# A change to a kernel

A Trainium2 kernel in raw Bass. Each change is traced through the code before it is run; then its result is given, and at the end why.

## The inputs

The reference program's inputs, by name, type and shape:

~~~text
x: float32 [16, 256, 128]
ctx_768: float32 [16, 64, 96]
mask_1x1xSxS2_bk0: bool [1, 1, 256, 64]
g_xattn: float32 [4]
g_ffn: float32 [4]
L0_xattn_Wq: float32 [128, 512]
L0_xattn_Wk: float32 [96, 512]
L0_xattn_Wv: float32 [96, 512]
L0_xattn_Wo: float32 [512, 128]
L0_xattn_bo: float32 [128]
L0_ffn_gate_w: float32 [8, 128]
L0_ffn_down_w: float32 [8, 64, 128]
L0_ffn_down_b: float32 [8, 64]
L0_ffn_up_w: float32 [8, 128, 64]
L0_ffn_up_b: float32 [8, 128]
L1_xattn_wq: float32 [128, 128]
L1_xattn_bq: float32 [128]
L1_xattn_wk: float32 [96, 128]
L1_xattn_bk: float32 [128]
L1_xattn_wv: float32 [96, 128]
L1_xattn_bv: float32 [128]
L1_xattn_wo: float32 [128, 128]
L1_xattn_bo: float32 [128]
L1_ffn_router_w: float32 [128, 8]
L1_ffn_router_b: float32 [8]
L1_ffn_we_gate: float32 [8, 128, 128]
L1_ffn_we_up: float32 [8, 128, 128]
L1_ffn_we_down: float32 [8, 128, 128]
L2_xattn_Wq: float32 [128, 1024]
L2_xattn_Wk: float32 [96, 1024]
L2_xattn_Wv: float32 [96, 1024]
L2_xattn_Wo: float32 [1024, 128]
L2_xattn_bo: float32 [128]
L2_ffn_gate_w: float32 [8, 128]
L2_ffn_gate_bias: float32 [8]
L2_ffn_w1: float32 [8, 128, 128]
L2_ffn_w3: float32 [8, 128, 128]
L2_ffn_w2: float32 [8, 128, 128]
L2_ffn_sw1: float32 [256, 128]
L2_ffn_sw3: float32 [256, 128]
L2_ffn_sw2: float32 [128, 256]
L3_xattn_ln_gamma: float32 [128]
L3_xattn_ln_beta: float32 [128]
L3_xattn_Wq: float32 [128, 1024]
L3_xattn_Wkv: float32 [96, 2048]
L3_xattn_Wo: float32 [1024, 128]
L3_xattn_bo: float32 [128]
L3_ffn_clip_x: float32 [1]
L3_ffn_clip_down: float32 [1]
L3_ffn_w_gate: float32 [352, 128]
L3_ffn_w_up: float32 [352, 128]
L3_ffn_w_down: float32 [128, 352]
~~~

## The kernel

This version passes the check below. Parts that the changes do not touch are left out, as marked.

~~~python
from contextlib import ExitStack
import concourse.bass as bass
from concourse import mybir
F32 = mybir.dt.float32
BF16 = mybir.dt.bfloat16
F32R = mybir.dt.float32r
U8 = mybir.dt.uint8
ALU = mybir.AluOpType
ACT = mybir.ActivationFunctionType
AX = mybir.AxisListType
ds = bass.ds
P = 128
BATCHES = 16
SEQ = 256
D = 128
KEYS = 64
DC = 96
TILES = BATCHES * SEQ // P
BANK = 512
GROUPS = TILES // 4
EPS = 1e-5
EXPERTS = 8
UP0 = 2 * EXPERTS * P
MAGIC = 12582912.0
QMAX = 127.0
NEG = -1e30
BIG = 3e38
# ... lines 28 to 41 left out
ATTN = []
for _l, (_heads, _dh, _rows) in enumerate([(8, 64, DC), (16, 8, DC + 1), (16, 64, DC), (16, 64, DC)]):
    ATTN.append(Layer(_l, _heads, _dh, _rows, ATTN[:]))
FIRST, LAST = -5, 36
OPENING = (-5, -4, -3)
OPENING_EXPERT = {0: -5, 2: -4, 4: -3}
class Signals:
    def __init__(self, sem):
# ... lines 50 to 59 left out
        self.f3_loaded = sem("f3_loaded")
        self.consts_made = sem("consts_made")
        self.consts2 = sem("consts2")
        self.tg_made = sem("tg_made")
# ... lines 64 to 71 left out
        self.n_evac = sem("n_evac")
# ... lines 73 to 171 left out
def opening(step):
    for t in OPENING:
        step(t, t % 4, t // 4)
def beside(step, t, between):
    step(t, t % 4, t // 4, between)
def steps(eng, step):
    for t in range(OPENING[-1] + 1, 4):
        step(t, t % 4, t // 4)
    with eng.Fori(1, 6) as i:
        for r in range(4):
            step(4 * i + r, r, i)
    for t in range(24, LAST):
        step(t, t % 4, t // 4)
def is_tile(n):
    return not isinstance(n, int) or 0 <= n < TILES
def is_pair(n):
    return not isinstance(n, int) or 0 <= n < BATCHES // 2
def is_batch(b):
    return not isinstance(b, int) or 0 <= b < BATCHES
def done(eng, sem, n):
    if not isinstance(n, int) or n >= 0:
        eng.wait_ge(sem, n + 1)
def link(eng, sm, count):
    def step_done(ins):
        count[0] += 1
        ins.then_inc(sm, 1)
        eng.wait_ge(sm, count[0])
    return step_done
def flamingo_program(nc, io):
    with ExitStack() as ctx:
        def sb(name, shape, dt=F32):
            return ctx.enter_context(nc.sbuf_tensor(name, shape, dt))
        def ps(name, shape, dt=F32):
            return ctx.enter_context(nc.psum_tensor(name, shape, dt))
        def sem(name):
            return ctx.enter_context(nc.semaphore(name))
        S = [ps("S0", [P, 1024]), ps("S1", [P, 1024])]
        PT = ps("PT", [P, 1024])
        GV = ps("GV", [P, BANK])
        OX = ps("OX", [P, BANK])
        halves = lambda t: (t[:, 0:BANK], t[:, BANK:2 * BANK])
        m_banks = [halves(PT), halves(S[0])]
        n_banks = [(GV[:, :], OX[:, :]), halves(S[1])]
        def wT_bank(c):
            return halves(S[1 - c // 2 % 2])[c % 2]
# ... lines 217 to 221 left out
        G = arena[:, 4096:8192].rearrange("p (n c) -> p n c", n=4)
        V = arena[:, 8192:10240].rearrange("p (n c) -> p n c", n=2)
# ... lines 224 to 230 left out
        M = sb("M", [P, 16, D])
        N = sb("N", [P, 16, D])
        ctx_b = sb("ctx_b", [P, 2, KEYS])
        ident = sb("ident", [P, P])
        ident_bf = sb("ident_bf", [P, P], BF16)
        ones = sb("ones", [P, P])
        neg_half = sb("neg_half", [P, 1])
        eps = sb("eps", [P, 1])
# ... lines 239 to 339 left out
            def load(dst, src, sm):
                sp.dma_start(dst, src).then_inc(sm, 16)
# ... lines 342 to 404 left out
        W_LOADS = [64, 160, 224, 288]
        @block.gpsimd
        def _(pool):
            pool.memset(ident[:, :], 0.0).then_inc(s.consts_made, 1)
            pool.memset(ones[:, :], 1.0).then_inc(s.consts_made, 1)
            pool.memset(neg_half[:, :], -0.5).then_inc(s.consts_made, 1)
            pool.memset(eps[:, :], EPS).then_inc(s.consts_made, 1)
            pool.memset(magic[:, :], MAGIC).then_inc(s.consts_made, 1)
            pool.memset(neg_magic[:, :], -MAGIC).then_inc(s.consts_made, 1)
            pool.memset(hmask[:, :], 1.0).then_inc(s.consts_made, 1)
            pool.memset(q_in[:, :, :, :], 0.0).then_inc(s.consts_made, 1)
            pool.iota(rev[:, :], pattern=[[-1, 8]], base=8, channel_multiplier=0,
                      allow_small_or_imprecise_dtypes=True).then_inc(s.consts_made, 1)
            pool.wait_ge(s.consts_made, 9)
            pool.affine_select(out=ident[:, :], in_=ident[:, :], compare_op=ALU.not_equal, fill=1.0, base=0,
                               pattern=[[-1, P]], channel_multiplier=1).then_inc(s.consts2, 1)
# ... lines 421 to 426 left out
            def attention(a):
                steps_of_layer = sum(TILES * (1 if b.l != 3 else 6) for b in ATTN[:a.l])
                per = 6 if a.l == 3 else 1
                def step(t, r, i, between=None):
                    T = a.tile0 + t
                    b = 2 * i + (r + 3) // 2
                    if r % 2 == 1 and is_batch(b):
                        par = ((r + 3) // 2) % 2
                        done(pool, s.v_done, a.fill0 + a.halves * (b - 2) + a.halves - 1)
                        pool.tensor_copy(ctx_b[0:DC + 1, par, :], ctxT[0:DC + 1, ds(b * KEYS, KEYS)]).then_inc(s.ctx_b_done, 1)
                    n = t + 4
                    if is_tile(n):
                        j = r
                        done(pool, s.mv_done, a.tile0 + n)
                        pool.tensor_tensor(rstd[:, j, 0:1], mv[:, j, 1:2], eps[:, :], ALU.add).then_inc(s.rstd_step, 1)
                        pool.wait_ge(s.rstd_step, steps_of_layer + per * n + 1)
                        if a.l != 3:
                            pool.tensor_tensor(rstd[:, j, 1:2], rstd[:, j, 0:1], neg_half[:, :], ALU.pow).then_inc(s.rstd_done, 1)
                        else:
                            pool.tensor_tensor(rstd[:, j, 2:3], rstd[:, j, 0:1], neg_half[:, :], ALU.pow).then_inc(s.rstd_step, 1)
                            pool.wait_ge(s.rstd_step, steps_of_layer + per * n + 2)
                            pool.tensor_tensor(rstd[:, j, 3:4], mv[:, j, 1:2], rstd[:, j, 2:3], ALU.mult).then_inc(s.rstd_step, 1)
                            pool.wait_ge(s.rstd_step, steps_of_layer + per * n + 3)
                            pool.tensor_tensor(rstd[:, j, 3:4], rstd[:, j, 3:4], rstd[:, j, 2:3], ALU.mult).then_inc(s.rstd_step, 1)
                            pool.wait_ge(s.rstd_step, steps_of_layer + per * n + 4)
                            pool.tensor_tensor(rstd[:, j, 3:4], rstd[:, j, 3:4], eps[:, :], ALU.add).then_inc(s.rstd_step, 1)
                            pool.wait_ge(s.rstd_step, steps_of_layer + per * n + 5)
                            pool.tensor_tensor(rstd[:, j, 3:4], rstd[:, j, 3:4], neg_half[:, :], ALU.pow).then_inc(s.rstd_step, 1)
                            pool.wait_ge(s.rstd_step, steps_of_layer + per * n + 6)
                            pool.tensor_tensor(rstd[:, j, 1:2], rstd[:, j, 2:3], rstd[:, j, 3:4], ALU.mult).then_inc(s.rstd_done, 1)
                    n, q = t - 1, (r + 3) % 4
                    if is_tile(n):
                        done(pool, s.mv2_done, a.tile0 + n)
                        pool.tensor_tensor(rstd2[:, q, 0:1], mv2[:, q, 1:2], eps[:, :], ALU.add).then_inc(s.rstd2_step, 1)
                        pool.wait_ge(s.rstd2_step, a.tile0 + n + 1)
                        pool.tensor_tensor(rstd2[:, q, 1:2], rstd2[:, q, 0:1], neg_half[:, :], ALU.pow).then_inc(s.rstd2_done, 1)
                    n = t + 1
                    if is_tile(n):
                        done(pool, s.zinv_done, a.tile0 + n)
                        pr = probs[:, (r + 1) % 4, 0:a.H * KEYS].rearrange("p (h k) -> p h k", h=a.H)
                        z = zinv[:, (r + 1) % 2, 0:a.H].unsqueeze(2).to_broadcast([P, a.H, KEYS])
                        pool.tensor_tensor(pr, pr, z, ALU.mult).then_inc(s.probs_done, 1)
                    b = 2 * i + (r + 4) // 2
                    if a.l == 1 and r % 2 == 0 and is_batch(b):
                        par = ((r + 4) // 2) % 2
                        done(pool, s.scores_done, a.tile0 + 2 * b - 3)
                        src = kT[:, ds(b * KEYS, KEYS)].unsqueeze(1).to_broadcast([P, 16, KEYS])
                        msk = hmask[:, :].unsqueeze(2).to_broadcast([P, 16, KEYS])
                        pool.tensor_tensor(G[:, par, :].rearrange("p (h k) -> p h k", h=16), src, msk,
                                           ALU.mult).then_inc(s.kbd_made, 1)
                return step
            def split(high, low, src, sm, n):
                pool.tensor_copy(high, src).then_inc(sm, 1)
                pool.wait_ge(sm, n + 1)
                pool.tensor_tensor(low, src, high.bitcast(F32), ALU.subtract).then_inc(sm, 1)
            def split_tokens(l, g, par):
                split(xh[:, par, :].rearrange("p a t -> p (a t)"), xl[:, par, :].rearrange("p a t -> p (a t)"),
                      xnT[:, ds(g * BANK, BANK)], s.x_split, 2 * (GROUPS * l + g))
            def moe_splits(l):
                E, K0 = ffn_tiles[l], k0[l]
                pool.wait_ge(s.xnT_copied, TILES * l)
                for g in range(2):
                    split_tokens(l, g, slice(g, g + 1))
                with pool.Fori(2, GROUPS) as g:
                    pool.wait_ge(s.gu_done, E * g + (K0 - E))
                    split_tokens(l, g, ds(g % 2, 1))
# ... lines 493 to 538 left out
            def over_partitions(n):
                pool.wait_ge(s.amax_done, n + 1)
                pool.partition_all_reduce(gmax[:, n:n + 1], amax1[:, n:n + 1], P, bass.bass_isa.ReduceOp.max).then_inc(s.gmax_done, 1)
# ... lines 542 to 547 left out
            def add_y(g, r):
                done(pool, s.y_mul, g)
                pool.tensor_tensor(x[:, ds(4 * g, 4), :], y[:, r, :, :], x[:, ds(4 * g, 4), :], ALU.add).then_inc(s.y_done, 1)
# ... lines 551 to 556 left out
        def _(act):
# ... lines 558 to 560 left out
            def gates():
                act.wait_ge(s.gates_loaded, GATES)
                act.activation(tg[:, :], gates_in[:, :], ACT.Tanh).then_inc(s.tg_made, 1)
                act.activation(sig[:, :], clip_in[:, :], ACT.Exp, scale=-1.0).then_inc(s.sig_exp, 1)
                act.wait_ge(s.tg_made, 1)
            def prep(a, between=None):
                K = a.K
                for c in range(a.wchunks):
                    n = a.prep0 + c
                    act.wait_ge(s.wt_done, n + 1)
                    act.activation(wT[:, c, 0:P + 2 * K], wT_bank(c)[:, 0:P + 2 * K], ACT.Copy).then_inc(s.wt_evac, 1)
                if between:
                    between()
                if a.small:
                    for q in range(2):
                        act.wait_ge(s.kT_done, q + 1)
                        act.activation(kT[:, BANK * q:BANK * q + BANK], S[0][:, BANK * q:BANK * q + BANK], ACT.Copy).then_inc(s.m_evac, 1)
                for q in range(a.H // 8):
                    for out, banks, sm, func, scale in ((M, m_banks[q], s.m_evac, ACT.Copy, a.scale),
                                                        (N, n_banks[q], s.n_evac, ACT.Identity, tg[0:K, a.l:a.l + 1])):
                        if out is M and a.small:
                            continue
                        act.wait_ge(s.m_done if out is M else s.mn_done, (a.md0 if out is M else a.mn0) + q + 1)
                        by_parity = out[0:K, 8 * q:8 * q + 8, :].rearrange("p (c e) d -> p e c d", e=2)
                        for e in range(2):
                            ins = act.activation(by_parity[:, e, :, :], banks[e][0:K, :].rearrange("p (c d) -> p c d", d=D), func, scale=scale)
                        ins.then_inc(sm, 1)
            def attention(a):
                routed, rt0 = a.l in (1, 2), TILES * (a.l - 1)
                def step(t, r, i, between=None):
# ... lines 591 to 596 left out
                    if is_tile(n):
# ... lines 598 to 602 left out
                        if a.l == 3:
                            act.activation(dst, OX[:, 0:P], ACT.Identity, scale=ln_g[:, :], bias=ln_b[:, :]).then_inc(s.xT_evac, 1)
                        else:
                            act.activation(dst, OX[:, 0:P], ACT.Copy).then_inc(s.xT_evac, 1)
                    n = t - 3
                    if is_tile(n):
                        done(act, s.xT2_done, a.tile0 + n)
                        dst = xn2T[:, (r + 1) % 2, :] if routed else xnT[:, ds(n * P, P)]
                        act.activation(dst, OX[:, P:2 * P], ACT.Copy, accum_out=token_sum[:, ds(n, 1)] if a.l == 0 else None).then_inc(s.xT2_evac, 1)
                    if routed and is_tile(t - 4):
                        done(act, s.router_done, rt0 + t - 4)
                        act.activation(lg[:, ds(t - 4, 1), :].rearrange("p a e -> p (a e)"), OX[:, 3 * P:3 * P + 8],
                                       ACT.Copy).then_inc(s.router_evac, 1)
                    def filled(k):
# ... lines 617 to 663 left out
            act.wait_ge(s.f0_logits, 1)
            act.activation(lg[0:16, 0, :], OX[0:16, 0:8], ACT.Copy, scale=1.0 / SEQ).then_inc(s.f0_lg, 1)
            act.wait_ge(s.route_step, ROUTE["exp0_ready"])
            act.activation(ra[0:16, 0, :], lg[0:16, 1, :], ACT.Exp).then_inc(s.f0_exp, 1)
            prep(ATTN[1])
            act.wait_ge(s.f0_router_T, 1)
            act.activation(w0T[:, :], OX[0:8, 0:BATCHES], ACT.Copy).then_inc(s.f0_T_evac, 1)
            act.wait_ge(s.f0_cols, 1)
            act.activation(w0col[:, :, :].rearrange("p j b -> p (j b)"), GV[:, 0:64], ACT.Copy).then_inc(s.f0_T_evac, 1)
            act.wait_ge(s.f0_loaded, 64)
            def gelu(g, r):
                for j in range(4):
                    done(act, s.up0_done, 4 * g + j)
                    if j == 0:
                        done(act, s.down0_done, g - 2)
                    act.activation(h0[:, r, j, :], S[j // 2][:, BANK * (j % 2):BANK * (j % 2) + BANK], ACT.Gelu,
                                   bias=db_col[:, j:j + 1]).then_inc(s.act0_done, 1)
# ... lines 681 to 687 left out
                def one(k, e):
                    done(act, s.gu_done, k)
                    done(act, s.hid_done, k - 2)
                    act.activation(silu[:, e % 2, :], S[0][:, BANK * (e % 2):BANK * (e % 2) + BANK], ACT.Silu).then_inc(s.silu_done, 1)
# ... lines 692 to 707 left out
            def second_exp():
                act.wait_ge(s.route_step, ROUTE["exp1_ready"])
                act.activation(r2[:, :], r1[:, :], ACT.Exp).then_inc(s.route_exp, 1)
# ... lines 711 to 731 left out
            def gate3(g):
                act.activation(xnT[:, ds(g * BANK, BANK)], xnT[:, ds(g * BANK, BANK)], ACT.Identity,
                               scale=sx[:, 1:2], bias=magic[:, :]).then_inc(s.x_scaled, 1)
            def integers_x(g):
                if isinstance(g, int) and g < 2:
                    act.wait_ge(s.x01_clamped, g + 1)
                else:
                    done(act, s.xq_clamped, g - 2)
                act.activation(xq[:, ds(g, 1), :].rearrange("p a t -> p (a t)"), xnT[:, ds(g * BANK, BANK)], ACT.Identity,
                               bias=neg_magic[:, :]).then_inc(s.xq_made, 1)
            def silu_of(g, c):
                done(act, s.gu3_done, 3 * g + c)
                done(act, s.h3_done, 3 * (g - 1) + c)
                src = S[0][:, BANK * c:BANK * c + BANK] if c < 2 else PT[:, 0:BANK]
                act.activation(silu3[:, c, :], src, ACT.Silu, scale=gscale[:, c:c + 1]).then_inc(s.silu3_done, 1)
            def group3(g):
                for c in range(3):
                    silu_of(g, c)
                if not isinstance(g, int) or g + 3 < GROUPS:
                    gate3(g + 3)
                if not isinstance(g, int) or g + 2 < GROUPS:
                    integers_x(g + 2)
# ... lines 754 to 763 left out
            def scale_h2(g):
                hv = hid3[:, 2, g * BANK:(g + 1) * BANK]
                act.activation(hv, hv, ACT.Identity, scale=sx[:, 3:4], bias=magic[:, :]).then_inc(s.h2_scaled, 1)
            def integers_h(g):
                done(act, s.h_scaled, g)
                done(act, s.h2_scaled, g)
                done(act, s.down3_done, g - 2)
                act.activation(hq[:, g % 2, :, :], hid3[:, :, g * BANK:(g + 1) * BANK], ACT.Identity, bias=neg_magic[:, :]).then_inc(s.hq_made, 1)
# ... lines 772 to 778 left out
        def _(dve):
            dve.memset(ctxT[DC:P, :], 1.0).then_inc(s.ctx_ones, 1)
            def prep(a):
                if a.l:
                    dve.wait_ge(s.add_row_made, 2 * a.l)
                dve.tensor_scalar(add_row[:, :], bo_in[:, a.l, :], tg[:, a.l:a.l + 1], 1.0 / a.H, ALU.mult, ALU.mult).then_inc(s.add_row_made, 1)
                dve.wait_ge(s.add_row_made, 2 * a.l + 1)
                row = N[DC:DC + 1, 0:a.H, :]
                bias = add_row[DC:DC + 1, :].unsqueeze(1).to_broadcast([1, a.H, D])
                if a.small:
                    dve.wait_ge(s.n_evac, a.mn0 + a.H // 8)
                    dve.tensor_tensor(row, row, bias, ALU.add).then_inc(s.add_row_made, 1)
                else:
                    dve.tensor_copy(row, bias).then_inc(s.add_row_made, 1)
            def attention(a):
                H = a.H
                W = H * KEYS
                def tokens(n):
                    return x[:, ds(n, 1), :].rearrange("p a d -> p (a d)")
                def step(t, r, i, between=None):
                    if is_tile(t - 1):
                        T, xt = a.tile0 + t - 1, tokens(t - 1)
                        dve.wait_ge(s.out_done, T + 1)
                        if a.l == 3:
                            dve.scalar_tensor_tensor(out=xt, in0=OX[:, 2 * P:3 * P], scalar=mask_row[:, (r + 1) % 2:(r + 1) % 2 + 1], in1=xt,
                                                     op0=ALU.add, op1=ALU.add).then_inc(s.x_done, 1)
                        else:
                            dve.tensor_tensor(xt, OX[:, 2 * P:3 * P], xt, ALU.add).then_inc(s.x_done, 1)
                    if is_tile(t + 4):
                        dve.bn_stats(stats[:, r, :], tokens(t + 4)).then_inc(s.stats_done, 1)
# ... lines 809 to 853 left out
                    if is_tile(n):
                        T = a.tile0 + n
# ... lines 856 to 876 left out
            def at(name):
                assert ROUTE[name] == route_count[0], (name, route_count[0])
# ... lines 879 to 928 left out
            def scale0(g, r):
                for j in range(4):
                    done(dve, s.act0_done, 4 * g + j)
                    for q in range(2):
                        hv = h0[:, r, j, 256 * q:256 * q + 256]
                        ins = dve.tensor_scalar(hv, hv, w0col[:, j, ds(2 * g + q, 1)], None, ALU.mult)
                    ins.then_inc(s.gated0_done, 1)
            def add0(g, r):
                done(dve, s.down0_done, g)
                xg = x[:, ds(4 * g, 4), :].rearrange("p t d -> p (t d)")
                dve.tensor_tensor(xg, PT[:, BANK * r:BANK * r + BANK], xg, ALU.add).then_inc(s.x0_done, 1)
            scale0(0, 0)
            scale0(1, 1)
            add0(0, 0)
            prep(ATTN[1])
            dve.wait_ge(s.f3_loaded, 80)
            dve.wait_ge(s.sig_exp, 1)
            q = link(dve, s.q_step, [0])
            q(dve.tensor_reduce(q_max[:, 0:6], q_in[:, 0:2, :, :].rearrange("p a c d -> p (a c) d"), AX.X, ALU.max, apply_absolute_value=True))
            q(dve.tensor_reduce(q_max[:, 6:7], q_in[:, 2, :, :].rearrange("p c d -> p (c d)"), AX.X, ALU.max, apply_absolute_value=True))
            for n in (2, 5):
                q(dve.memset(q_max[96:P, n:n + 1], 1.0))
            q(dve.tensor_scalar(q_max[:, 0:7], q_max[:, 0:7], 1.0 / QMAX, None, ALU.mult))
            q(dve.reciprocal(q_inv[:, 0:7], q_max[:, 0:7]))
            q(dve.tensor_scalar(row_d[:, :], ident[:, :], q_max[:, 6:7], tg[:, 7:8], ALU.mult, ALU.mult))
            q(dve.tensor_scalar(sig[:, :], sig[:, :], 1.0, None, ALU.add))
            q(dve.reciprocal(sig[:, :], sig[:, :]))
            q(dve.tensor_scalar(sig[:, :], sig[:, :], 1.0 / QMAX, None, ALU.mult))
            with dve.Fori(1, 4) as i:
                scale0(2 * i, 0)
                add0(2 * i - 1, 1)
                scale0(2 * i + 1, 1)
                add0(2 * i, 0)
            step1 = attention(ATTN[1])
            opening(step1)
            add0(GROUPS - 1, 1)
            dve.wait_ge(s.x0_done, GROUPS)
            steps(dve, step1)
            def bct(v):
                return v.unsqueeze(2).to_broadcast([P, TILES, 8])
            def moe(l, step):
                E, K0 = ffn_tiles[l], k0[l]
                def product(k, e):
                    done(dve, s.silu_done, k)
                    done(dve, s.down_done, k - 2)
                    dve.tensor_tensor(hid[:, e % 2, :], S[1][:, BANK * (e % 2):BANK * (e % 2) + BANK], silu[:, e % 2, :],
                                      ALU.mult).then_inc(s.hid_done, 1)
                def gather(k, g, e):
                    done(dve, s.down_done, k)
                    done(dve, s.acc_done, k - 1)
                    for q in range(4):
                        xt = x[:, ds(4 * g + q, 1), :].rearrange("p a d -> p (a d)")
                        ins = dve.scalar_tensor_tensor(
                            out=xt, in0=PT[:, BANK * (e % 2) + P * q:BANK * (e % 2) + P * q + P],
                            scalar=gate[:, ds(4 * g + q, 1), e:e + 1].rearrange("p a b -> p (a b)"), in1=xt,
                            op0=ALU.mult, op1=ALU.add)
                    ins.then_inc(s.acc_done, 1)
                product(K0, 0)
                for e in range(E):
                    product(K0 + e + 1, (e + 1) % E)
                    gather(K0 + e, 0, e)
                with dve.Fori(1, GROUPS - 1) as g:
                    for e in range(E):
                        product(E * g + (K0 + e + 1), (e + 1) % E)
                        gather(E * g + (K0 + e), g, e)
                g = GROUPS - 1
                dve.wait_ge(s.acc_done, K0 + E * g)
                for e in range(E):
                    def product_gather():
                        if e + 1 < E:
                            product(K0 + E * g + e + 1, e + 1)
                        gather(K0 + E * g + e, g, e)
                    if e in OPENING_EXPERT:
                        beside(step, OPENING_EXPERT[e], product_gather)
                    else:
                        product_gather()
                dve.wait_ge(s.acc_done, K0 + E * GROUPS)
            dve.wait_ge(s.router_evac, TILES)
            route(dve.tensor_tensor(lg[:, :, :], lg[:, :, :],
                                    router_b[:, :].unsqueeze(1).to_broadcast([P, TILES, 8]), ALU.add))
            top2(TILES, P, lg[:, :, :], ra[:, :, :], rb[:, :, :], oh1[:, :, :], oh2[:, :, :], m1[:, :], m2[:, :], r1[:, :])
            route(dve.tensor_tensor(r1[:, :], m2[:, :], m1[:, :], ALU.subtract))
            at("exp1_ready")
            dve.wait_ge(s.route_exp, 1)
            route(dve.tensor_scalar(r1[:, :], r2[:, :], 1.0, None, ALU.add))
            route(dve.reciprocal(m1[:, :], r1[:, :]))
            route(dve.tensor_tensor(m2[:, :], r2[:, :], m1[:, :], ALU.mult))
            route(dve.tensor_tensor(ra[:, :, :], oh1[:, :, :], bct(m1[:, :]), ALU.mult))
            route(dve.tensor_tensor(rb[:, :, :], oh2[:, :, :], bct(m2[:, :]), ALU.mult))
            route(dve.tensor_tensor(ra[:, :, :], ra[:, :, :], rb[:, :, :], ALU.add))
            route(dve.tensor_scalar(gate[:, :, 0:8], ra[:, :, :], tg[:, 5:6], None, ALU.mult))
            prep(ATTN[2])
            step2 = attention(ATTN[2])
            moe(1, step2)
            steps(dve, step2)
            dve.wait_ge(s.router_evac, 2 * TILES)
            route(dve.tensor_reduce(m1[:, :], lg[:, :, :], AX.X, ALU.max))
            route(dve.tensor_tensor(lg[:, :, :], lg[:, :, :], bct(m1[:, :]), ALU.subtract))
            at("exp2_ready")
            for q in range(5):
                dve.wait_ge(s.w2_evac, q + 1)
                dve.tensor_tensor(w_low[:, BANK * q:BANK * q + BANK], S[0][:, BANK * (q % 2):BANK * (q % 2) + BANK],
                                  w_high[:, BANK * q:BANK * q + BANK].bitcast(F32), ALU.subtract).then_inc(s.w2_low, 1)
            dve.wait_ge(s.route_exp, 2)
            route(dve.tensor_reduce(r1[:, :], ra[:, :, :], AX.X, ALU.add))
            route(dve.reciprocal(r2[:, :], r1[:, :]))
            route(dve.tensor_tensor(gate[:, :, 0:8], ra[:, :, :], bct(r2[:, :]), ALU.mult))
            route(dve.tensor_tensor(lg[:, :, :], gate[:, :, 0:8], gbias[:, :].unsqueeze(1).to_broadcast([P, TILES, 8]), ALU.add))
            top2(TILES, P, lg[:, :, :], ra[:, :, :], rb[:, :, :], oh1[:, :, :], oh2[:, :, :], m1[:, :], m2[:, :], r1[:, :])
            route(dve.tensor_tensor(oh1[:, :, :], oh1[:, :, :], oh2[:, :, :], ALU.add))
            route(dve.tensor_tensor(oh2[:, :, :], gate[:, :, 0:8], oh1[:, :, :], ALU.mult))
            route(dve.tensor_scalar(gate[:, :, 0:8], oh2[:, :, :], tg[:, 6:7], None, ALU.mult))
            route(dve.tensor_copy(gate[:, :, 8:10], tg[:, 6:7].unsqueeze(1).to_broadcast([P, TILES, 2])))
            prep(ATTN[3])
            step3 = attention(ATTN[3])
            moe(2, step3)
            steps(dve, step3)
            q3 = link(dve, s.q3_step, [0])
            dve.wait_ge(s.xT2_evac, 4 * TILES)
            dve.wait_ge(s.amax_x_done, TILES)
            dve.tensor_reduce(amax1[:, 0:1], amax_x[:, :], AX.X, ALU.max).then_inc(s.amax_done, 1)
            dve.wait_ge(s.gmax_done, 1)
            q3(dve.tensor_tensor(sx[:, 0:1], gmax[:, 0:1], sig[:, 0:1], ALU.mult))
            q3(dve.reciprocal(sx[:, 1:2], sx[:, 0:1]))
            q3(dve.tensor_scalar(gscale[:, :], q_max[:, 0:6], sx[:, 0:1], None, ALU.mult))
            assert Q3["x_scale"] == 3
            def clamp(g):
                xg = xnT[:, g * BANK:(g + 1) * BANK]
                done(dve, s.x_scaled, g)
                dve.tensor_scalar(xg, xg, MAGIC + QMAX, MAGIC - QMAX - 1.0, ALU.min, ALU.max).then_inc(s.x01_clamped, 1)
            def product(g, c):
                done(dve, s.silu3_done, 3 * g + c)
                src = S[1][:, BANK * c:BANK * c + BANK] if c < 2 else PT[:, BANK:2 * BANK]
                dve.scalar_tensor_tensor(out=hid3[:, c, ds(g * BANK, BANK)], in0=src, scalar=gscale[:, 3 + c:4 + c],
                                         in1=silu3[:, c, :], op0=ALU.mult, op1=ALU.mult).then_inc(s.h3_done, 1)
            def maximum(g):
                done(dve, s.h3_done, 3 * g + 2)
                dve.tensor_reduce(amax[:, ds(g, 1)], hid3[:, :, ds(g * BANK, BANK)], AX.XY, ALU.max, apply_absolute_value=True).then_inc(s.q3_step, 1)
            clamp(0)
            clamp(1)
            for c in range(3):
                product(0, c)
            with dve.Fori(1, GROUPS) as g:
                product(g, 0)
                maximum(g - 1)
                product(g, 1)
                product(g, 2)
            maximum(GROUPS - 1)
            dve.wait_ge(s.q3_step, 3 + GROUPS)
            dve.tensor_reduce(amax1[:, 1:2], amax[:, 0:GROUPS], AX.X, ALU.max).then_inc(s.amax_done, 1)
            dve.wait_ge(s.gmax_done, 2)
            q3 = link(dve, s.q3_step, [3 + GROUPS])
            q3(dve.tensor_tensor(sx[:, 2:3], gmax[:, 1:2], sig[:, 1:2], ALU.mult))
            q3(dve.reciprocal(sx[:, 3:4], sx[:, 2:3]))
            assert Q3["h_scale"] == 3 + GROUPS + 2
            dve.wait_ge(s.q_evac, 4)
            q3(dve.tensor_scalar(row_scale[:, :], row_scale[:, :], sx[:, 2:3], None, ALU.mult))
            def scale_h(g):
                hv = hid3[:, 0:2, g * BANK:(g + 1) * BANK]
                dve.tensor_scalar(hv, hv, sx[:, 3:4], MAGIC, ALU.mult, ALU.add).then_inc(s.h_scaled, 1)
            def clamp_h(g):
                hv = hq[:, g % 2, :, :]
                done(dve, s.hq_made, g)
                dve.tensor_scalar(hv, hv, QMAX, -QMAX - 1.0, ALU.min, ALU.max).then_inc(s.h_clamped, 1)
            def scale_y(g):
                r = g % 2
                done(dve, s.down3_done, g)
                done(dve, s.y_done, g - 2)
                dve.tensor_tensor(y[:, r, :, :], PT[:, BANK * r:BANK * r + BANK].rearrange("p (t d) -> p t d", d=D),
                                  row_scale[:, :].unsqueeze(1).to_broadcast([P, 4, D]), ALU.mult).then_inc(s.y_mul, 1)
            scale_h(0)
            for g in range(-2, GROUPS):
                if g + 3 < GROUPS:
                    scale_h(g + 3)
                if g >= 0:
                    scale_y(g)
                if g + 2 < GROUPS:
                    clamp_h(g + 2)
        @block.tensor
        def _(pe):
            def mm(out, lhsT, rhs, start=True, stop=True):
                return pe.matmul(out, lhsT, rhs, start=start, stop=stop)
            pe.wait_ge(s.consts2, 4)
            pe.wait_ge(s.ctx_loaded, 16)
            for n in range(8):
                ins = pe.transpose(S[0][0:DC, P * n:P * n + P], ctx_in[:, n, :], ident[:, :])
                if n % 4 == 3:
                    ins.then_inc(s.ctxT_done, 1)
            def prep(a):
                K = a.K
                pe.wait_ge(s.attn_w_loaded, W_LOADS[a.l])
                if a.l == 0:
                    pe.wait_ge(s.ctxT_evac, 2)
                for c in range(a.wchunks):
                    if c >= 4:
                        pe.wait_ge(s.wt_evac, a.prep0 + c - 3)
                    if c == 2 and a.l == 3:
                        pe.wait_ge(s.w2_evac, 8)
                        pe.wait_ge(s.w2_low, 5)
                    o = wT_bank(c)
                    pe.transpose(o[:, 0:P], wq_in[:, c * P:c * P + P], ident[:, :])
                    pe.transpose(o[:, P:P + K], wk_in[0:K, c * P:c * P + P], ident[0:K, 0:K])
                    pe.transpose(o[:, P + K:P + 2 * K], wv_in[0:K, c * P:c * P + P], ident[0:K, 0:K]).then_inc(s.wt_done, 1)
                pe.wait_ge(s.wt_evac, a.prep0 + min(a.wchunks, 4))
                if a.small:
                    for q in range(2):
                        mm(S[0][:, BANK * q:BANK * q + BANK], wk_in[0:K, 0:P], ctxT[0:K, BANK * q:BANK * q + BANK]).then_inc(s.kT_done, 1)
                    pe.wait_ge(s.kvm_made, 1)
                for q in range(a.H // 8):
                    heads = [(h, slice(P * (h // 2 % 4), P * (h // 2 % 4) + P), slice(64 * (h % 2), 64 * (h % 2) + 64))
                             for h in range(8 * q, 8 * q + 8)]
                    if q == 1:
                        pe.wait_ge(s.wt_evac, a.prep0 + a.wchunks)
                    if not a.small:
                        for h, cols, rows in heads:
                            ins = mm(m_banks[q][h % 2][0:K, cols], wT[rows, h // 2, P:P + K], wT[rows, h // 2, 0:P])
                        ins.then_inc(s.m_done, 1)
                    for h, cols, rows in heads:
                        if a.small:
                            ins = mm(n_banks[q][h % 2][0:K, cols], kvm[:, h, :], wo_in[:, 0:P])
                        else:
                            c = h // 2
                            ins = mm(n_banks[q][h % 2][0:K, cols], wT[rows, c, P + K:P + 2 * K], wo_in[rows, c * P:c * P + P])
                    ins.then_inc(s.mn_done, 1)
                pe.wait_ge(s.m_evac, a.mn0 + a.H // 8)
                pe.wait_ge(s.n_evac, a.mn0 + a.H // 8)
            def attention(a):
                H, K = a.H, a.K
                routed, rt0 = a.l in (1, 2), TILES * (a.l - 1)
                def step(t, r, i, between=None):
                    n = t + 2
                    if is_tile(n):
                        T, p = a.tile0 + n, r % 2
                        gb = 2 * i + (r + 2) // 2
                        pe.wait_ge(s.xT_evac, T + 1)
                        done(pe, s.sub_done, T - 2)
                        if a.small:
                            pe.wait_ge(s.q1_evac, n + 1)
                            pe.wait_ge(s.kbd_made, gb + 1)
                        else:
                            pair = i + (r + 2) // 4
                            pe.wait_ge(s.g_evac, a.gfill0 + 2 * a.halves * pair + 2 * a.halves)
                            gs = ds(2 * (pair % 2) + ((r + 2) // 2) % 2, 1)
                        for k in range(a.halves):
                            o = S[p][:, BANK * k:BANK * k + BANK]
                            cols = slice(BANK * k, BANK * k + BANK)
                            if a.small:
                                ins = mm(o, qT[:, p, :], G[:, ((r + 2) // 2) % 2, cols])
                            else:
                                ins = mm(o, xT[:, p, :], G[:, gs, cols].rearrange("p a c -> p (a c)"), stop=a.l != 3)
                            if a.l == 3:
                                ins = mm(o.rearrange("p (h k) -> p h k", h=8), ident_bf[:, :],
                                         mask_add[:, p, :].unsqueeze(1).to_broadcast([P, 8, KEYS]), start=False)
                        ins.then_inc(s.scores_done, 1)
                    if is_tile(t + 3) or is_tile(t - 3) or (routed and is_tile(t - 4)):
                        if isinstance(t, int):
                            done(pe, s.x_done, a.tile0 + min(t - 1, TILES - 1))
                            if not is_tile(t - 1):
                                done(pe, s.xT_evac, a.tile0 + min(t + 2, TILES - 1))
                                done(pe, s.xT2_evac, a.tile0 + max(min(t - 4, TILES - 1), -1))
                                if routed:
                                    done(pe, s.router_evac, rt0 + max(t - 5, -1))
                        else:
                            pe.wait_ge(s.x_done, a.tile0 + t)
                    if routed and is_tile(t - 4):
                        pe.wait_ge(s.xT2_evac, a.tile0 + t - 3)
                        if a.l == 1:
                            pe.wait_ge(s.f1_loaded, 64)
                        mm(OX[:, 3 * P:3 * P + 8], xn2T[:, r % 2, :], router_w[:, :] if a.l == 1 else gwT[:, 1, :]).then_inc(s.router_done, 1)
                    if is_tile(t + 3):
                        pe.wait_ge(s.xn_done, a.tile0 + t + 4)
                        pe.transpose(OX[:, 0:P], xn[:, (r + 3) % 2, :], ident[:, :]).then_inc(s.xT_done, 1)
                    if is_tile(t - 3):
                        pe.wait_ge(s.xn2_done, a.tile0 + t - 2)
                        pe.transpose(OX[:, P:2 * P], xn2[:, (r + 1) % 2, :], ident[:, :]).then_inc(s.xT2_done, 1)
                    def fill(k):
                        if r % 2 == 1:
                            pair, kk = i + (r + 5) // 4, k + (a.halves if r == 1 else 0)
                            if a.small or not is_pair(pair):
                                return
                            if k == 0:
                                done(pe, s.v_evac, a.fill0 + a.halves * (2 * i + (r + 3) // 2) - 1)
                                if isinstance(t, int) and t == FIRST + 2:
                                    done(pe, s.g_evac, a.gfill0 + kk - 1)
                                if a.l == 0:
                                    pe.wait_ge(s.ctxT_evac, 2)
                            else:
                                done(pe, s.g_evac, a.gfill0 + 2 * a.halves * pair + kk - 1)
                            for h in range(4):
                                ins = mm(GV[:, P * h:P * h + P], M[0:K, 4 * kk + h, :], ctxT[0:K, ds(pair * P, P)])
                            ins.then_inc(s.g_done, 1)
                        else:
                            b = 2 * i + (r + 2) // 2
                            if not is_batch(b):
                                return
                            par = ((r + 2) // 2) % 2
                            if k == 0:
                                pe.wait_ge(s.ctx_b_done, BATCHES * a.l + b + 1)
                                m = b + 1 if not isinstance(b, int) else min(b + 1, BATCHES - 1)
                                if a.small:
                                    pe.wait_ge(s.q1_evac, t + 3)
                                else:
                                    done(pe, s.g_evac, a.gfill0 + a.halves * m + a.halves - 1)
                            else:
                                done(pe, s.v_evac, a.fill0 + a.halves * b + k - 1)
                                if a.small:
                                    pe.wait_ge(s.q1_evac, t + 4)
                            rhs = N[0:DC + 1, 8 * k:8 * k + 8, :].rearrange("p (c e) d -> p e c d", e=2)
                            for e in range(2):
                                ins = mm(GV[64 * e:64 * e + 64, :].rearrange("p (c d) -> p c d", d=D), ctx_b[0:DC + 1, par, :], rhs[:, e, :, :])
                            ins.then_inc(s.v_done, 1)
                    if a.halves == 2:
                        fill(0)
                    def turn(k):
                        pe.wait_ge(s.probs_done, a.tile0 + t + 1)
                        done(pe, s.turned_evac, a.half0 + a.halves * (t - 1) + k)
                        for c in range(4):
                            o = BANK * k + P * c
                            ins = pe.transpose(PT[:, o:o + P], probs[:, r, o:o + P], ident[:, :])
                        ins.then_inc(s.turned, 1)
                    def output():
                        vb = 2 * i + r // 2
                        pe.wait_ge(s.v_evac, a.fill0 + a.halves * vb + a.halves)
                        if is_tile(t + 3):
                            pe.wait_ge(s.xT_evac, a.tile0 + t + 4)
                        if is_tile(t - 3):
                            pe.wait_ge(s.xT2_evac, a.tile0 + t - 2)
                        if routed and is_tile(t - 4):
                            pe.wait_ge(s.router_evac, rt0 + t - 3)
                        for c in range(a.C):
                            if c % 4 == 0:
                                done(pe, s.turned_evac, a.half0 + a.halves * t + c // 4)
                            ins = mm(OX[:, 2 * P:3 * P], pT[:, r % 2, P * c:P * c + P], V[:, (r // 2) % 2, P * c:P * c + P],
                                     start=(c == 0), stop=(c == a.C - 1))
                        ins.then_inc(s.out_done, 1)
                    if is_tile(t):
                        turn(0)
                    if is_tile(t) and a.halves == 2:
                        turn(1)
                    if a.small and is_tile(t + 3):
                        pe.wait_ge(s.xT_evac, a.tile0 + t + 4)
                        if r % 2 == 0:
                            done(pe, s.v_evac, a.fill0 + a.halves * (2 * i + (r + 2) // 2))
                        else:
                            done(pe, s.v_evac, a.fill0 + a.halves * (2 * i + (r + 1) // 2) + a.halves - 1)
                        mm(GV[:, 0:P], wq1, xT[:, (r + 3) % 2, :]).then_inc(s.q1_done, 1)
                    if between:
                        between()
                    if not a.small:
                        fill(a.halves - 1)
                    if is_tile(t):
                        output()
                    if a.small:
                        fill(1)
                return step
            prep(ATTN[0])
            pe.wait_ge(s.add_row_made, 2)
            step = attention(ATTN[0])
            opening(step)
            steps(pe, step)
            pe.wait_ge(s.mask_made, 5)
            pe.wait_ge(s.xT2_evac, TILES)
            pe.wait_ge(s.f0_loaded, 64)
            pe.wait_ge(s.small_loaded, SMALL)
            for q in range(2):
                for j in range(4):
                    src = down_in[:, j, :] if q == 0 else up_in[:, j, :]
                    ins = pe.transpose(S[0][:, BANK * q + P * j:BANK * q + P * j + P], src, ident[:, :])
                ins.then_inc(s.w0_done, 1)
            for n in range(2):
                ins = pe.transpose(GV[:, 8 * n:8 * n + 8], gw_in[:, n, :], ident[0:8, 0:8])
            pe.transpose(GV[:, 16:20], db_in[:, :], ident[0:4, 0:4]).then_inc(s.gwT_done, 1)
            pe.wait_ge(s.gwT_evac, 1)
            pe.wait_ge(s.route_step, ROUTE["pooled"])
            mm(OX[0:16, 0:8], pooled[:, :], gwT[:, 0, :]).then_inc(s.f0_logits, 1)
            pe.wait_ge(s.w0_evac, 2)
            pe.wait_ge(s.w0_low, 1)
            pe.wait_ge(s.f0_lg, 1)
            prep(ATTN[1])
            pe.wait_ge(s.route_step, ROUTE["gates0"])
            pe.transpose(OX[0:8, 0:BATCHES], lg[0:16, 2, :], ident[0:16, 0:16]).then_inc(s.f0_router_T, 1)
            pe.wait_ge(s.f0_T_evac, 1)
            pe.wait_ge(s.sel_step, 3)
            for j in range(4):
                ins = mm(GV[:, 16 * j:16 * j + 16], sel_e[:, j, :], w0T[:, :])
            ins.then_inc(s.f0_cols, 1)
            def up0(g, r):
                pe.wait_ge(s.x_split, 2 * g + 2)
                for j in range(4):
                    done(pe, s.act0_done, 4 * (g - 1) + j)
                    o = S[j // 2][:, BANK * (j % 2):BANK * (j % 2) + BANK]
                    cols = slice(UP0 + P * j, UP0 + P * j + P)
                    mm(o, w_low[:, cols], xh[:, r, :], stop=False)
                    mm(o, w_high[:, cols], xl[:, r, :], start=False, stop=False)
                    mm(o, w_high[:, cols], xh[:, r, :], start=False).then_inc(s.up0_done, 1)
            def down0(g, r):
                done(pe, s.gated0_done, 4 * g + 3)
                done(pe, s.x0_done, g - 2)
                for q in range(4):
                    o = PT[:, BANK * r + P * q:BANK * r + P * q + P]
                    for j in range(4):
                        mm(o, h0[:, r, j, P * q:P * q + P], w0[:, 4 + j, :], start=(j == 0), stop=False)
                    ins = mm(o, ones[0:8, :], w0bias[:, ds(2 * g + q // 2, 1), :].rearrange("p a d -> p (a d)"), start=False)
                ins.then_inc(s.down0_done, 1)
            up0(0, 0)
            up0(1, 1)
            pe.wait_ge(s.gates_made, 1)
            down0(0, 0)
            up0(2, 0)
            down0(1, 1)
            up0(3, 1)
            down0(2, 0)
            with pe.Fori(2, 4) as i:
                up0(2 * i, 0)
                down0(2 * i - 1, 1)
                up0(2 * i + 1, 1)
                down0(2 * i, 0)
            down0(GROUPS - 1, 1)
            pe.wait_ge(s.wq1_copied, 1)
            step1 = attention(ATTN[1])
            opening(step1)
            pe.wait_ge(s.x0_done, GROUPS)
            def moe(l, step, down_w):
                E, K0 = ffn_tiles[l], k0[l]
                def gate_up(k, g, e):
                    if e == 0:
                        pe.wait_ge(s.x_split, 2 * GROUPS * l + 2 * g + 2)
                    par = slice(g % 2, g % 2 + 1) if isinstance(g, int) else ds(g % 2, 1)
                    high, low = (v[:, par, :].rearrange("p a t -> p (a t)") for v in (xh, xl))
                    for n, sm in enumerate((s.silu_done, s.hid_done)):
                        done(pe, sm, k - 2)
                        cols = slice(P * (E * n + e), P * (E * n + e) + P)
                        o = S[n][:, BANK * (e % 2):BANK * (e % 2) + BANK]
                        mm(o, w_low[:, cols], high, stop=False)
                        mm(o, w_high[:, cols], low, start=False, stop=False)
                        ins = mm(o, w_high[:, cols], high, start=False)
                    ins.then_inc(s.gu_done, 1)
                def down(k, e):
                    done(pe, s.hid_done, k)
                    done(pe, s.acc_done, k - 2)
                    for q in range(4):
                        o = BANK * (e % 2) + P * q
                        ins = mm(PT[:, o:o + P], hid[:, e % 2, P * q:P * q + P], down_w[:, e, :])
                    ins.then_inc(s.down_done, 1)
                if l == 1:
                    pe.wait_ge(s.w_split, 2)
                gate_up(K0, 0, 0)
                for e in range(E):
                    gate_up(K0 + e + 1, (e + 1) // E, (e + 1) % E)
                    down(K0 + e, e)
                with pe.Fori(1, GROUPS - 1) as g:
                    for e in range(E):
                        gate_up(E * g + (K0 + e + 1), g + (e + 1) // E, (e + 1) % E)
                        down(E * g + (K0 + e), e)
                g = GROUPS - 1
                for e in range(E):
                    def next_gate_up():
                        if e + 1 < E:
                            gate_up(K0 + E * g + e + 1, g, e + 1)
                    if e in OPENING_EXPERT:
                        beside(step, OPENING_EXPERT[e], next_gate_up)
                    else:
                        next_gate_up()
                    down(K0 + E * g + e, e)
            pe.wait_ge(s.add_row_made, 4)
            steps(pe, step1)
            pe.wait_ge(s.router_evac, TILES)
            prep(ATTN[2])
            step2 = attention(ATTN[2])
            moe(1, step2, moe1[:, 2, :, :])
            pe.wait_ge(s.hid_done, k0[2])
            pe.wait_ge(s.add_row_made, 6)
            steps(pe, step2)
            pe.wait_ge(s.f2_loaded, 96)
            for q in range(8):
                if q >= 2:
                    pe.wait_ge(s.w2_evac, q - 1)
                    pe.wait_ge(s.w2_low, min(q - 1, 5))
                for n in range(4 * q, min(30, 4 * q + 4)):
                    o = BANK * (q % 2) + P * (n % 4)
                    ins = pe.transpose(S[0][:, o:o + P], moe2_in[:, n // 10, n % 10, :], ident[:, :])
                ins.then_inc(s.w2_done, 1)
            pe.wait_ge(s.router_evac, 2 * TILES)
            prep(ATTN[3])
            step3 = attention(ATTN[3])
            moe(2, step3, moe2_down)
            pe.wait_ge(s.hid_done, k0[2] + GROUPS * 10)
            pe.wait_ge(s.add_row_made, 8)
            steps(pe, step3)
            pe.wait_ge(s.q_step, Q3["weights"])
            pe.wait_ge(s.q_round, 11)
            for n in range(3):
                if n == 2:
                    pe.wait_ge(s.q_evac, 1)
                for c in range(3):
                    ins = pe.transpose(S[n % 2][:, P * c:P * c + P], q_in[:, n, c, :], ident[:, :])
                ins.then_inc(s.q_done, 1)
            mm(GV[:, 0:D], ones[:, :], row_d[:, :]).then_inc(s.q3_rs, 1)
            pe.wait_ge(s.q_evac, 4)
            def gate_up3(g):
                done(pe, s.xq_made, g)
                rhs = xq[:, ds(g, 1), :].rearrange("p a t -> p (a t)")
                for c in range(3):
                    done(pe, s.silu3_done, 3 * (g - 1) + c)
                    mm(S[0][:, BANK * c:BANK * c + BANK] if c < 2 else PT[:, 0:BANK], wq3[:, 0, c, :], rhs)
                    done(pe, s.h3_done, 3 * (g - 1) + c)
                    mm(S[1][:, BANK * c:BANK * c + BANK] if c < 2 else PT[:, BANK:2 * BANK], wq3[:, 1, c, :], rhs).then_inc(s.gu3_done, 1)
            gate_up3(0)
            with pe.Fori(1, GROUPS) as g:
                gate_up3(g)
            def down3(g, r):
                done(pe, s.h_clamped, g)
                if not isinstance(g, int) or g >= 2:
                    done(pe, s.y_mul, g - 2)
                for q in range(4):
                    for c in range(3):
                        ins = mm(PT[:, BANK * r + P * q:BANK * r + P * q + P], hq[:, r, c, P * q:P * q + P], wq3[:, 2, c, :],
                                 start=(c == 0), stop=(c == 2))
                ins.then_inc(s.down3_done, 1)
            pe.wait_ge(s.h3_done, 3 * GROUPS)
            down3(0, 0)
            down3(1, 1)
            with pe.Fori(1, 4) as i:
                for r in range(2):
                    down3(2 * i + r, r)
GATES = 5 * 16
SMALL = 11 * 16
ROUTE = {"pooled": 1, "exp0_ready": 3, "gates0": 23, "exp1_ready": 36, "exp2_ready": 45}
Q3 = {"inverses": 6, "weights": 10, "x_scale": 3, "h_scale": 3 + GROUPS + 2}
_INS = ["x", "ctx_768", "mask_1x1xSxS2_bk0", "g_xattn", "g_ffn",
        "L0_xattn_Wq", "L0_xattn_Wk", "L0_xattn_Wv", "L0_xattn_Wo", "L0_xattn_bo",
        "L0_ffn_gate_w", "L0_ffn_down_w", "L0_ffn_down_b", "L0_ffn_up_w", "L0_ffn_up_b",
        "L1_xattn_wq", "L1_xattn_bq", "L1_xattn_wk", "L1_xattn_bk", "L1_xattn_wv", "L1_xattn_bv",
        "L1_xattn_wo", "L1_xattn_bo",
        "L1_ffn_router_w", "L1_ffn_router_b", "L1_ffn_we_gate", "L1_ffn_we_up", "L1_ffn_we_down",
        "L2_xattn_Wq", "L2_xattn_Wk", "L2_xattn_Wv", "L2_xattn_Wo", "L2_xattn_bo",
        "L2_ffn_gate_w", "L2_ffn_gate_bias", "L2_ffn_w1", "L2_ffn_w3", "L2_ffn_w2", "L2_ffn_sw1", "L2_ffn_sw3",
        "L2_ffn_sw2",
        "L3_xattn_ln_gamma", "L3_xattn_ln_beta", "L3_xattn_Wq", "L3_xattn_Wkv", "L3_xattn_Wo", "L3_xattn_bo",
        "L3_ffn_clip_x", "L3_ffn_clip_down", "L3_ffn_w_gate", "L3_ffn_w_up", "L3_ffn_w_down"]
def kernel(**inputs):
    import numpy as np
    import concourse.bacc as bacc
    from concourse.bass_utils import run_bass_kernel_spmd
    nc = bacc.Bacc("TRN2", target_bir_lowering=False, num_devices=1)
    arrays, io = {}, {}
    for name in _INS:
        a = np.ascontiguousarray(inputs[name])
        arrays[f"in_{name}"] = a
        io[name] = nc.dram_tensor(f"in_{name}", a.shape, mybir.dt.from_np(a.dtype), kind="ExternalInput").ap()
    io["out"] = nc.dram_tensor("out", (BATCHES, SEQ, D), F32, kind="ExternalOutput").ap()
    flamingo_program(nc, io)
    got = run_bass_kernel_spmd(nc, [arrays], core_ids=[0])
    return got.results[0]["out"]
~~~

## The check

Each version is built for the chip and then run in the instruction-level simulator with its race detector on. The run must end, and the outputs must be finite and agree with the reference within bounds. A version can fail by a data race, a semaphore race, a deadlock, NaN or inf, wrong values, a read of memory that it has not written, or a refusal by the build. The simulator fills memory that was never written with NaN and refuses most reads of bytes that still belong to an earlier tile.

## Change 1, to the kernel above

~~~diff
--- before.py
+++ after.py
@@ -1108,12 +1108,18 @@
         def _(pe):
             def mm(out, lhsT, rhs, start=True, stop=True):
                 return pe.matmul(out, lhsT, rhs, start=start, stop=stop)
+            def keep_busy(count):
+                for _ in range(count):
+                    mm(OX[:, 0:P], ones[:, :], ones[:, :])
+            pe.wait_ge(s.consts_made, 2)
+            keep_busy(WARM_UP)
             pe.wait_ge(s.consts2, 4)
             pe.wait_ge(s.ctx_loaded, 16)
             for n in range(8):
                 ins = pe.transpose(S[0][0:DC, P * n:P * n + P], ctx_in[:, n, :], ident[:, :])
                 if n % 4 == 3:
                     ins.then_inc(s.ctxT_done, 1)
+            keep_busy(0)
             def prep(a):
                 K = a.K
                 pe.wait_ge(s.attn_w_loaded, W_LOADS[a.l])
@@ -1150,6 +1156,8 @@
                             c = h // 2
                             ins = mm(n_banks[q][h % 2][0:K, cols], wT[rows, c, P + K:P + 2 * K], wo_in[rows, c * P:c * P + P])
                     ins.then_inc(s.mn_done, 1)
+                if a.l == 0:
+                    keep_busy(6)
                 pe.wait_ge(s.m_evac, a.mn0 + a.H // 8)
                 pe.wait_ge(s.n_evac, a.mn0 + a.H // 8)
             def attention(a):
@@ -1453,6 +1461,7 @@
                     down3(2 * i + r, r)
 GATES = 5 * 16
 SMALL = 11 * 16
+WARM_UP = 14
 ROUTE = {"pooled": 1, "exp0_ready": 3, "gates0": 23, "exp1_ready": 36, "exp2_ready": 45}
 Q3 = {"inverses": 6, "weights": 10, "x_scale": 3, "h_scale": 3 + GROUPS + 2}
 _INS = ["x", "ctx_768", "mask_1x1xSxS2_bk0", "g_xattn", "g_ffn",
~~~

### Trace

1. The diff, hunk by hunk.
- Hunk 1 adds `keep_busy(count)`, which issues `mm(OX[:, 0:P], ones[:, :], ones[:, :])` with start and stop at their default True. It also adds `pe.wait_ge(s.consts_made, 2)` and `keep_busy(WARM_UP)` at the head of the PE stream, and `keep_busy(0)` after the eight context transposes. It touches PSUM bank OX columns 0 to 127, the SBUF tensor `ones`, and semaphore `consts_made`.
- Hunk 2 adds `keep_busy(6)` inside PE `prep` for `a.l == 0`. It sits after the `mn_done` increment and before the waits on `m_evac` and `n_evac`. It touches OX columns 0 to 127.
- Hunk 3 sets `WARM_UP = 14`.

2. Operand legality. `ones` is `sb("ones", [P, P])`, fp32, 128 by 128, in SBUF. The output is `OX[:, 0:P]`, fp32, 128 partitions by 512 bytes, inside one 2 KiB bank. Stationary [128,128] and moving [128,128] give [128,128], so shapes match. The existing `mm(GV[:, 0:D], ones[:, :], row_d[:, :])` has the same form. No space is added.

3. Is `ones` written before the first warm-up read? The printed Pool increments of `consts_made` are ident (1), ones (2), neg_half (3), eps (4), magic (5), neg_magic (6), hmask (7), q_in (8) and iota (9), which agrees with `pool.wait_ge(s.consts_made, 9)`. All nine come from Pool. Each of its cores takes instructions in order, and an instruction completes only when all eight cores are done, so memset 2 cannot complete after memset 3. The value 2 therefore means that ident and ones have both landed. Any later increment only raises the count. The wait is met by `pool.memset(ones[:, :], 1.0).then_inc(s.consts_made, 1)`.

4. Does the 14-matmul burst at the head collide with another use of OX? On PE nothing precedes it. ACT reads OX only behind `mn_done`, `xT_done`, `xT2_done`, `router_done` or `f0_logits` in the printed lines, and DVE behind `out_done`. All of those increments come from PE matmuls or transposes later in program order, and PE matmuls complete in program order. The burst is finished before any such reader can begin. The context transposes write `S[0]`, which is a different tensor. The burst raises no semaphore, so no count shifts.

5. `keep_busy(0)` runs `range(0)` and emits nothing.

6. The burst in `prep(ATTN[0])`. Layer 0 is `(8, 64, DC)`: H = 8, K = 96. The PE loop `for q in range(a.H // 8)` runs once, with q = 0. `n_banks = [(GV[:, :], OX[:, :]), halves(S[1])]`, so `n_banks[0][1]` is OX. The N matmuls write `n_banks[q][h % 2][0:K, cols]` with cols starting at `P * (h // 2 % 4)`:
- h = 0, 2, 4, 6 go to GV at columns 0, 128, 256, 384.
- h = 1, 3, 5, 7 go to OX at columns 0, 128, 256, 384.

Head 1's N is thus in OX[0:96, 0:128]. After h = 7 comes `ins.then_inc(s.mn_done, 1)`, giving `mn_done` = 1 if layer 0's `mn0` is 0 (the Layer body is left out; the base does not alter what follows).

7. Who reads those bytes? ACT `prep`, at q = 0, first evacuates M from `m_banks[0]` (the two halves of PT) after `m_done`. It then waits for `mn_done` to reach `a.mn0 + 1` and runs two activations over `banks[e][0:K, :]`: e = 0 reads GV, e = 1 reads all 512 columns of OX. The second raises `n_evac`.

8. Does anything hold the six new matmuls until that read is over? Between the `mn_done` increment and `keep_busy(6)` there is only `if a.l == 0:`. The statement that would protect OX, `pe.wait_ge(s.n_evac, a.mn0 + a.H // 8)`, follows the burst. The last wait before it is on `wt_evac`, ahead of all N matmuls, and says nothing of the OX evacuation. PE therefore writes OX[:, 0:128] with no order against ACT's read of OX[0:96, 0:512].

9. The consequence. Start is True, so each burst matmul overwrites; every element becomes the sum of 128 ones, 128.0. ACT has GV to read first, so the burst very likely lands before or during the OX read. Head 1's N would then be 128 times the tanh gate: finite and wrong. By the Trainium skill's PSUM page, a TensorE write and a ScalarE read in one bank and quadrant at once is also a bank collision. The conflict is unordered on every schedule.

10. Remaining places. Later PE users of OX (the attention transposes, after `prep` ends) follow the `n_evac` wait and are in order behind the burst. `prep` of layers 1 to 3 emits no burst. No new wait can block for ever: `consts_made` reaches 9 without PE.

11. Weighing. The head burst is ordered and harmless. The burst in `prep` writes the bank that still holds layer 0's odd-head N, ahead of its evacuation wait. Wrong values would follow in the output, but the unordered write against ACT's read is met first, with the race detector on. The forecast is a data race on OX.

Verdict before the run: it fails with a data race (chance of passing: 3 in 100).

### Result

The version failed with a data race.

~~~text
PsumBankConflict: PSUM bank conflict (core 0): Activation READ(OX) and the earlier PE WRITE(OX) both use PSUM bank 7, partitions 0-31, and nothing orders them: the earlier instruction is PE instruction #56 and engine Activation is only synchronized with PE instructions through #50.
Prior Instruction I-7735 :  PE Matmult out=[dt.float32@OX_set:[[512, 128], [1, 128]]] in=[dt.float32@ones_set:[[128, 128], [1, 128]], dt.float32@ones_set:[[128, 128], [1, 128]]] start_tensor_calc=True stop_tensor_calc=True tile_size=(128, 128) tile_position=(0, 0) 
Current Instruction I-1562 : ACT Activation out=[dt.float32@N_set+128:[[2048, 96], [256, 4], [1, 128]]] in=[dt.float32@OX_set:[[512, 96], [1, 512]], 0, dt.float32@tg_set:[[8, 96], [1, 1]], 0] func=ActivationFunctionType.Identity  update:S[n_evac]++1
~~~

## Trying a fix

Step 8 found this. PE instruction #50 is the last N matmul, which raises `mn_done`; #56 is the sixth burst matmul. ACT's `n_evac` read of OX is synchronized only through #50. The burst needs a drained bank: `S[1]`, freed by the earlier `wt_evac` wait.

~~~diff
--- before.py
+++ after.py
@@ -1111,5 +1111,5 @@
             def keep_busy(count):
                 for _ in range(count):
-                    mm(OX[:, 0:P], ones[:, :], ones[:, :])
+                    mm(S[1][:, 0:P], ones[:, :], ones[:, :])
             pe.wait_ge(s.consts_made, 2)
             keep_busy(WARM_UP)
~~~

Layer 0's four chunks leave `S[1]` and `S[0]` before the M matmuls, by the `wt_evac` wait, and its M and N use PT, GV and OX. The next printed writes of `S[1]` are PE transposes or scores with start True, in queue order behind both bursts. No count or space changes. A left-out early reader of `S[1]`, or an objection to the wait for 2 on `consts_made`, remains a small risk. Chance of passing: 93 in 100.

The patched version passed the check.

The run confirms the bank choice; the patched version was not run on a chip. The patch cures the fault: the six matmuls keep their place ahead of the `n_evac` wait and add no wait. It also moves the head burst to `S[1]`, which the fault did not require. "Layer 0's four chunks" rests on the left-out Layer body, though the message's #50 fits four. Nothing is given up, and the printed code shows no other filler matmul that meets a pending read.

## Why change 1 failed

Where another engine's pending read of a 32-partition quadrant of a PSUM bank does not itself wait for a new TensorE write there, that write may come only after the read is over, and a raised `mn_done` only lets that read start. Before the change, PE's `n_evac` wait at the end of `prep` stood between the N matmuls and the next write of OX.

The fault is real on a chip: a burst write that lands before the read replaces head 1's N, and where the two overlap in time, the Trainium skill's PSUM page says that such a collision mostly corrupts the read. Not run on a chip.

The trace in hindsight. The forecast was right. Steps 6 to 8 decided it. Step 4 is false in "ACT reads OX only behind" its five semaphores: ACT also reads `OX[0:8, 0:BATCHES]` behind `f0_router_T`, which PE also raises later, so its conclusion stands. Step 6 left the Layer body open, and #50 fits its reading. The result names only the burst in `prep`. The patched version moves the head burst to `S[1]` too, so its pass does not test step 4's finding that the head burst is harmless on OX.

To carry over. When filler matmuls are added to a PE stream, check for the chosen bank whether another engine still has to read it, and whether PE's wait for that evacuation stands before the filler or only after it.
